# A change to a kernel

A Trainium2 kernel in raw Bass. Each change is traced through the code before it is run; then its result is given, and at the end why.

## The inputs

From the reference program:

~~~python
kernel_name = 'mk_prb_d4_jaxref_r8_f64f32'
~~~

The reference program's inputs, by name, type and shape:

~~~text
L0_attn_x: float32 [8, 512, 128]
L0_attn_Wqkv: float32 [128, 384]
L0_attn_Wproj: float32 [128, 128]
L0_attn_bproj: float32 [128]
L0_attn_q_scale: float32 [8]
L0_attn_k_scale: float32 [8]
L0_ffn_gate_w: float32 [10, 128]
L0_ffn_gate_b: float32 [10]
L0_ffn_expert_w: float32 [8, 128, 128]
L0_ffn_expert_b: float32 [8, 128]
L1_attn_Wq: float32 [64, 128]
L1_attn_bq: float32 [64]
L1_attn_Wk: float32 [64, 128]
L1_attn_bk: float32 [64]
L1_attn_Wv: float32 [64, 128]
L1_attn_bv: float32 [64]
L1_attn_decay: float32 [64]
L1_attn_Wo: float32 [128, 64]
L1_attn_bo: float32 [128]
L1_ffn_gate_w: float32 [8, 128]
L1_ffn_w1: float32 [8, 128, 128]
L1_ffn_w2: float32 [8, 128, 128]
L2_attn_Wq: float32 [512, 128]
L2_attn_Wk: float32 [512, 128]
L2_attn_Wv: float32 [1024, 128]
L2_ffn_w1_w: float32 [512, 128]
L2_ffn_w1_s: float32 [512]
L2_ffn_w2_w: float32 [512, 128]
L2_ffn_w2_s: float32 [512]
L2_ffn_h1_w: float32 [512, 512]
L2_ffn_h1_s: float32 [512]
L2_ffn_h2_w: float32 [512, 512]
L2_ffn_h2_s: float32 [512]
L2_ffn_w3_w: float32 [128, 512]
L2_ffn_w3_s: float32 [128]
L3_attn_xw: float32 [128]
L3_attn_rW: float32 [128, 128]
L3_attn_kW: float32 [128, 128]
L3_attn_vW: float32 [128, 128]
L3_attn_gW: float32 [128, 128]
L3_attn_r_la: float32 [64, 128]
L3_attn_r_lb: float32 [128, 64]
L3_attn_r_ll: float32 [128]
L3_attn_k_la: float32 [64, 128]
L3_attn_k_lb: float32 [128, 64]
L3_attn_k_ll: float32 [128]
L3_attn_v_la: float32 [64, 128]
L3_attn_v_lb: float32 [128, 64]
L3_attn_v_ll: float32 [128]
L3_attn_g_la: float32 [64, 128]
L3_attn_g_lb: float32 [128, 64]
L3_attn_g_ll: float32 [128]
L3_attn_d_la: float32 [64, 128]
L3_attn_d_lb: float32 [128, 64]
L3_attn_d_ll: float32 [128]
L3_attn_ln_w: float32 [8]
L3_attn_ln_b: float32 [8]
L3_attn_oW: float32 [128, 128]
L3_attn_init_state: float32 [16, 8, 8]
L3_attn_u: float32 [128]
L3_ffn_W1: float32 [512, 128]
L3_ffn_b1: float32 [512]
L3_ffn_W2: float32 [128, 512]
L3_ffn_b2: float32 [128]
~~~

## The kernel

This version passes the check below. Parts that the changes do not touch are left out, as marked.

~~~python
from contextlib import ExitStack
import numpy as np
import concourse.bass as bass
from concourse import mybir
F32 = mybir.dt.float32
BF16 = mybir.dt.bfloat16
ALU = mybir.AluOpType
ACT = mybir.ActivationFunctionType
AX_X = mybir.AxisListType.X
B, T, D = 8, 512, 128
NTOK = B * T
P = 128
NBLK = T // P
NT = NTOK // P
# ... lines 15 to 22 left out
H2, R2 = 8, 64
FF = 512
FT = FF // P
# ... lines 26 to 30 left out
def col(a):
    return pad_rows(np.asarray(a, np.float32).reshape(-1, 1))
# ... lines 33 to 37 left out
def constants():
# ... lines 39 to 62 left out
    c["causal"] = (same_chunk & (i[None, :] >= i[:, None])).astype(np.float32)
    c["chunk_of"] = (i[:, None] // C1 == np.arange(P // C1)[None, :]).astype(np.float32)
    same_head = i[:, None] // 8 == i[None, :] // 8
# ... lines 66 to 71 stand in the diff
    k = constants()
    wqkv = f["L0_attn_Wqkv"]
    common = {"mean_all": k["mean_all"], "centre_all": k["centre_all"], "ident": k["ident"], "mean_head": k["mean_head"]}
    first = {
# ... lines 76 to 78 left out
        "qs_col": col(np.tile(f["L0_attn_q_scale"], H0)), "ks_col": col(np.tile(f["L0_attn_k_scale"], H0)),
# ... lines 80 to 85 left out
    second = {
# ... lines 87 to 91 left out
        "decay_col": col(np.tile(f["L1_attn_decay"], 2)), "decay_row": row(f["L1_attn_decay"]),
        "chunk_o_pow": k["chunk_o_pow"], "chunk_v_pow": k["chunk_v_pow"], "causal": k["causal"], "chunk_of": k["chunk_of"],
        "up1": f["L1_ffn_w1"].transpose(2, 0, 1).reshape(P, -1),
# ... lines 95 to 101 stand in the diff
        "w3_2": tiles_of_rows(f["L2_ffn_w3_w"].T),
    }
# ... lines 104 to 110 stand in the diff
    lb = {n: f[f"L3_attn_{n}_lb"].T for n in "rkvgd"}
    vw = f["L3_attn_vW"].T
    spread = (np.arange(P) // 8)[None, :] * 8 + np.arange(8)[:, None]
# ... lines 114 to 123 left out
    fourth = {
# ... lines 125 to 130 left out
        "ln_w": col(np.tile(f["L3_attn_ln_w"], H3)), "ln_b": col(np.tile(f["L3_attn_ln_b"], H3)),
# ... lines 132 to 136 left out
def single(a):
    return a.bitcast(mybir.dt.float32r)
def at(b, n=T):
    return bass.ts(b, n)
# ... lines 141 to 150 left out
def layer_norm(nc, ctx, sh, xc, ps, x_loaded=None):
    mean_done, centred, squared, var_done, rstd_done, normed = (
        ctx.enter_context(nc.semaphore(n))
        for n in ("mean_done", "centred", "squared", "var_done", "rstd_done", "normed"))
    x, xn, w = sh["x"], sh["xn"], sh["common"]
    def ahead(eng, n, first, second, between=None):
# ... lines 157 to 165 left out
    def tensor(pe):
        def mean(b):
# ... lines 168 to 178 left out
    def vector(dve):
        def centre(b):
            dve.wait_ge(mean_done, b + 1)
            nc.vector.tensor_tensor(xc[:, at(b)], x[:, at(b)], ps[:, b, :], ALU.subtract).then_inc(centred, 1)
# ... lines 183 to 186 left out
    def scalar(act):
        def square(b):
            act.wait_ge(centred, b + 1)
            nc.scalar.activation(xn[:, at(b)], xc[:, at(b)], ACT.Square).then_inc(squared, 1)
        def rstd(b):
            act.wait_ge(var_done, b + 1)
            nc.scalar.activation(xn[:, at(b)], ps[:, b, :], ACT.Ln, bias=sh["eps"][:, 0:1])
            act.drain()
            nc.scalar.activation(xn[:, at(b)], xn[:, at(b)], ACT.Exp, scale=-0.5).then_inc(rstd_done, 1)
# ... lines 196 to 200 left out
        last = nc.tensor.matmul(ps[:, t * n:(t + 1) * n], xn[:, t * P:(t + 1) * P], gate, start=True, stop=True)
# ... lines 202 to 217 left out
        for others, before in ((slice(0, e), ALU.is_ge), (slice(e, n), ALU.is_gt)):
# ... lines 219 to 222 left out
def layer0_norm(nc, sh):
    x, xn, w = sh["x"], sh["xn"], sh["w"][0]
    with ExitStack() as ctx:
        xc = ctx.enter_context(nc.sbuf_tensor("n0_xc", [P, NTOK], F32))
        ps = ctx.enter_context(nc.psum_tensor("n0_ps", [P, 8, 512], F32))
        ln_pe, ln_dve, ln_act, _ = layer_norm(nc, ctx, sh, xc, ps, sh["x_loaded"])
# ... lines 229 to 255 left out
    first, second, last = (2 * slot0(("centre1", n)) for n in range(3))
# ... lines 257 to 265 left out
    order = [("qk", 0), ("v", 0), ("ms", 0), ("rep", 0, 0), ("rep", 0, 1)]
# ... lines 267 to 286 left out
        sb = lambda name, shape, dt=F32: ctx.enter_context(nc.sbuf_tensor(name, shape, dt))
        sem = lambda name: ctx.enter_context(nc.semaphore(name))
# ... lines 289 to 292 left out
        probs = [sb(f"probs0_{i}", [P, 4, T]) for i in range(3)]
        qk, sq, inv = sb("qk", [P, 2, T]), sb("sq", [P, 2, T]), sb("inv", [P, 2, T])
        high, low = sb("qk_high", [P, 2, T]), sb("qk_low", [P, 2, T])
        o_sb = sb("o_sb", [P, 4, T])
        nd, rden, on = sb("nd", [P, 2, T]), sb("rden", [P, T]), sb("on", [P, T])
# ... lines 298 to 301 left out
        first = cwb[:, :, :].rearrange("p e t -> p (e t)")[:, 0:NT * E0 * E0].rearrange("p (t e f) -> p t e f", t=NT, e=E0)
# ... lines 303 to 305 left out
        ps_o, ps_y = (sh["ps01"][:, n, :] for n in (BANK_O0, BANK_Y0))
# ... lines 307 to 327 left out
        def empty(eng, use):
            n = turn_of[use]
            if n >= RING0:
                eng.wait_ge(ring_read[n % RING0], n // RING0)
            return ps_ring[:, n % RING0, :, :], ring_done[n % RING0]
        def filled(eng, use):
            n = turn_of[use]
            eng.wait_ge(ring_done[n % RING0], n // RING0 + 1)
            return ps_ring[:, n % RING0, :, :], ring_read[n % RING0]
        def was_read(eng, use):
            n = turn_of[use]
            eng.wait_ge(ring_read[n % RING0], n // RING0 + 1)
# ... lines 340 to 434 left out
            def take_v(b):
                ps, read = filled(dve, ("v", b))
                if b > 1:
                    dve.wait_ge(pv_done, (b - 1) * SETS)
                nc.vector.tensor_copy(v[b % 2][:, :, :, 0:8], ps[:, 0, :].rearrange("p (m h c) -> p m h c", m=NBLK, c=8)
                                      ).then_inc(read, 1)
# ... lines 441 to 760 left out
        sb = lambda name, shape, dt=F32: ctx.enter_context(nc.sbuf_tensor(name, shape, dt))
        sem = lambda name: ctx.enter_context(nc.semaphore(name))
        pr = sb("n1_prob", [P, NT, E1])
        first = sb("n1_first", [P, NT, E1, E1])
# ... lines 765 to 787 left out
        ps = sh["ps01"]
# ... lines 789 to 797 left out
        o_done, o_read, o_ready = sem("o_done1"), sem("o_read1"), sem("o_ready1")
        centred, squared, variance, rstd_done, normed = (sem(n) for n in ("centred1b", "squared1b", "variance1b", "rstd_done1b", "normed1"))
# ... lines 800 to 876 left out
            def centre(b):
                if b - 6 >= SCALED_AHEAD1:
                    pe.wait_ge(normed, b - 6 - SCALED_AHEAD1 + 1)
                nc.tensor.matmul(ps[:, centre_bank1(b), :], sh["common"]["centre_all"], x[:, at(b)], start=True, stop=True).then_inc(centred, 1)
# ... lines 881 to 924 left out
            def square(b):
                act.wait_ge(centred, b - AHEAD1 + 1)
                nc.scalar.activation(xn[:, at(b)], ps[:, centre_bank1(b), :], ACT.Square).then_inc(squared, 1)
            def rstd(b):
                act.wait_ge(variance, b - VARIANCES_AHEAD1 + 1)
                nc.scalar.activation(xn[:, at(b)], ps[:, variance_bank1(b), :], ACT.Ln, bias=sh["eps"][:, 0:1])
                act.drain()
                nc.scalar.activation(xn[:, at(b)], xn[:, at(b)], ACT.Exp, scale=-0.5).then_inc(rstd_done, 1)
# ... lines 933 to 1082 left out
def layer1_experts(nc, sh):
    x, xn, w = sh["x"], sh["xn"], sh["w"][1]
    with ExitStack() as ctx:
        sb = lambda name, shape, dt=F32: ctx.enter_context(nc.sbuf_tensor(name, shape, dt))
        sem = lambda name: ctx.enter_context(nc.semaphore(name))
        score = [sb(f"score{i}", [P, HALF1, T]) for i in range(3)]
        h = sb("h1", [P, HS1, T])
        hs = sb("hs1", [P, 3, T])
        ps_h = ctx.enter_context(nc.psum_tensor("ps_h1", [P, 4, 512], F32))
        ps_y = ctx.enter_context(nc.psum_tensor("ps_y1", [P, 2, 512], F32))
        ps_n = ctx.enter_context(nc.psum_tensor("ps_n2", [P, 2, 512], F32))
        xh, xl = sb("x1_high", [P, 2, T]), sb("x1_low", [P, 2, T])
        up_high, up_low = sh["up1_high"], sh["up1_low"]
        high_ready, xl_ready = sem("high_ready1"), sem("xl_ready1")
# ... lines 1097 to 1126 left out
        def _(pool):
# ... lines 1128 to 1135 left out
        def _(act):
# ... lines 1137 to 1163 left out
        def _(dve):
            def weigh(b, e):
# ... lines 1166 to 1174 left out
                nc.vector.tensor_tensor(hs[:, n % 3, :], h[:, n % HS1, :], score[half % 3][:, i, :], ALU.mult).then_inc(hs_ready, 1)
# ... lines 1176 to 1192 left out
        def _(pe):
            def up(n):
# ... lines 1195 to 1203 left out
                split_products(nc, ps_h[:, n % 4, :], (up_high[:, of], up_low[:, of]), (xh[:, b % 2, :], xl[:, b % 2, :])).then_inc(up_done, 1)
# ... lines 1205 to 1219 left out
            for n in range(LEAD1, B * E1 + LEAD1):
# ... lines 1221 to 1229 left out
                if n == VARIANCE2:
# ... lines 1231 to 1269 stand in the diff
        last = nc.tensor.matmul(out, single(lhsT), single(rhs), start=(start and n == 0), stop=(stop and n == 2))
    return last
def layer2_mix(nc, sh):
    x, w, wh, wl = sh["x"], sh["w"][3], sh["w2_high"], sh["w2_low"]
    ident, mean_all = sh["common"]["ident"], sh["common"]["mean_all"]
    turn_of = {use: n for n, use in enumerate(ring_order2())}
    top_of = {use: n for n, use in enumerate(top_order2())}
    with ExitStack() as ctx:
        sb = lambda name, shape, dt=F32: ctx.enter_context(nc.sbuf_tensor(name, shape, dt))
        sem = lambda name: ctx.enter_context(nc.semaphore(name))
        xc, sq, xb = (sh["xn"][:, at(i)] for i in range(3))
# ... lines 1281 to 1288 stand in the diff
        gate = [(gate_high[:, t, :], gate_low[:, t, :]) for t in range(FT)]
        hidden = {"h1": [(xh, xl), (hid_high, hid_low), gate[0], gate[1]],
                  "h2": [gate[2], gate[3], (xh, xl), (hid_high, hid_low)]}
        half_s1, s12 = sb("half_s1", [P, FT]), sb("s12", [P, FT])
        ones_row = sb("ones_row2", [P, P])
# ... lines 1294 to 1306 stand in the diff
        high_ready = sem("high_ready2")
        tanh_ready, raw_used = sem("tanh_ready2"), sem("raw_used2")
        gate_high_ready, gate_low_ready = sem("gate_high_ready2"), sem("gate_low_ready2")
        hid_ready, hid_high_ready, hid_low_ready = sem("hid_ready2"), sem("hid_high_ready2"), sem("hid_low_ready2")
# ... lines 1311 to 1317 stand in the diff
            n = turn_of[use]
            if n >= RING2:
                eng.wait_ge(ring_read[n % RING2], n // RING2)
            return ps_ring[:, n % RING2, :, :], ring_done[n % RING2]
        def filled(eng, use):
            n = turn_of[use]
            eng.wait_ge(ring_done[n % RING2], n // RING2 + 1)
            return ps_ring[:, n % RING2, :, :], ring_read[n % RING2]
        def was_read(eng, use):
            n = turn_of[use]
            eng.wait_ge(ring_read[n % RING2], n // RING2 + 1)
        def top_empty(eng, use):
            if top_of[use]:
# ... lines 1331 to 1338 stand in the diff
            eng.wait_ge(top_read, top_of[use] + 1)
        @block.sync
        def _(sp):
            sp.dma_start(sh["w"][5].tensor[:, :], sh["w_dram"][5]).then_inc(sh["w_loaded"][5], 16)
            sp.wait_ge(rows_zero, 2)
            for n in range(B * PAIRS):
# ... lines 1345 to 1347 left out
                for j in range(2):
                    sp.dma_start(sh_row[n % 2][64 * j:64 * j + 1, :].rearrange("o (m t) -> o m t", t=P),
                                 rows[NBLK * j:NBLK * j + NBLK, n % 2, :]).then_inc(sh_loaded[n % 2], 16)
        @block.gpsimd
# ... lines 1352 to 1370 stand in the diff
                act.wait_ge(squared, 2 * b - 1)
                nc.scalar.activation(sq[:, :], xc[:, :], ACT.Square).then_inc(squared, 1)
            def rstd(b):
                ps, read = filled(act, ("var", b))
                nc.scalar.activation(sq[:, :], ps[:, 0, :], ACT.Ln, bias=sh["eps"][:, 0:1]).then_inc(read, 1)
# ... lines 1376 to 1383 stand in the diff
                if n >= 2:
                    act.wait_ge(raw_used, n - 1)
# ... lines 1386 to 1394 stand in the diff
                    for j in range(2):
                        t = 2 * i + j
# ... lines 1397 to 1407 stand in the diff
                    act.wait_ge(hid_low_ready, 2 * B * FT)
                nc.scalar.activation(spread3, sh["xn"][:, at(k)], ACT.Square).then_inc(norm3_act, 1)
            def root3(k):
                ps, read = filled(act, ("var3", k))
                nc.scalar.activation(spread3, ps[:, 0, :], ACT.Ln, bias=sh["eps"][:, 0:1]).then_inc(read, 1)
                act.drain()
# ... lines 1414 to 1441 stand in the diff
                ps, read = filled(dve, ("mean", b))
                nc.vector.tensor_tensor(xc[:, :], x[:, at(b)], ps[:, 0, :], ALU.subtract).then_inc(read, 1)
                dve.drain()
                dve.sem_inc(squared, 1)
# ... lines 1446 to 1461 stand in the diff
# ... lines 1462 to 1481 left out
            def maximum(b, p, m):
                n = b * PAIRS + p
                ps, read = top_filled(dve, ("max", b, p, m)) if p < 2 else filled(dve, ("max", b, p, m))
                if m == 0 and n >= 2:
                    filled(dve, ("turn", (n - 2) // PAIRS, (n - 2) % PAIRS))
                nc.vector.reduce_max(negmax[:, n % 2, :, m], ps[:, :, :], AX_X, negate=True).then_inc(read, 1)
            def take_rows(b, p):
                n = b * PAIRS + p
                ps, read = filled(dve, ("turn", b, p))
# ... lines 1491 to 1512 stand in the diff
                nc.vector.scalar_tensor_tensor(x[:, at(b)], ps[:, 0, :], w["s3_2"], x[:, at(b)], ALU.mult, ALU.add).then_inc(read, 1)
            def centre3(k):
# ... lines 1515 to 1519 left out
                nc.vector.tensor_tensor(sh["xn"][:, at(k)], x[:, at(k)], ps[:, 0, :], ALU.subtract).then_inc(read, 1)
# ... lines 1521 to 1525 left out
# ... lines 1526 to 1543 stand in the diff
                take_rows(b, 0)
                maximum(b, 1, 0)
                split_hidden(b, "h2", 0)
                maximum(b, 1, 1)
                maximum(b, 1, 2)
                split_hidden(b, "h2", 1)
# ... lines 1550 to 1573 stand in the diff
            def weight(name, first, n=P):
                return wh[name][:, first:first + n], wl[name][:, first:first + n]
            def average(b, name, of):
                ps, done = empty(pe, (name, b))
                if name == "var":
                    pe.wait_ge(squared, 2 * b)
# ... lines 1580 to 1586 stand in the diff
# ... lines 1587 to 1593 left out
            def gates(b, t):
                ps, done = empty(pe, ("gate", b, t))
# ... lines 1596 to 1606 stand in the diff
# ... lines 1607 to 1639 left out
            def maxima(b, p, m):
# ... lines 1641 to 1648 left out
            def turn_max(b, p):
                n = b * PAIRS + p
                if p < 2:
                    top_was_read(pe, ("max", b, p, NBLK - 1))
                else:
                    was_read(pe, ("max", b, p, NBLK - 1))
                ps, done = empty(pe, ("turn", b, p))
                nc.tensor.transpose(ps[0:2 * NBLK, 0, 0:P], negmax[:, n % 2, :, :].rearrange("p j m -> p (j m)"),
                                    ident).then_inc(done, 1)
            def scores(b, p, m):
# ... lines 1659 to 1664 stand in the diff
# ... lines 1665 to 1667 left out
                for j in range(2):
# ... lines 1669 to 1710 stand in the diff
                maxima(b, 1, 0)
                hide2(b, 1, lambda: maxima(b, 1, 1))
                maxima(b, 1, 2)
                scores(b, 0, 0)
                scores(b, 0, 1)
                down(b, lambda: maxima(b, 1, 3))
# ... lines 1717 to 1741 stand in the diff
# ... lines 1742 to 1744 left out
def ring_order3():
    order = []
# ... lines 1747 to 1752 left out
def layer3_mix(nc, sh):
    x, xn, w, early, second = sh["x"], sh["xn"], sh["w"][4], sh["w"][5], sh["w"][6]
    mean_all, mean_head = sh["common"]["mean_all"], sh["common"]["mean_head"]
    last = B - 1
    turn_of = {use: n for n, use in enumerate(ring_order3())}
    with ExitStack() as ctx:
        sb = lambda name, shape, dt=F32: ctx.enter_context(nc.sbuf_tensor(name, shape, dt))
        sem = lambda name: ctx.enter_context(nc.semaphore(name))
# ... lines 1761 to 1763 left out
        mixed = {n: sb(f"mixed_{n}", [P, T]) for n in "drkgv"}
        r, k, decay = (sb(f"{n}3", [P, 2, T]) for n in ("r", "k", "decay"))
        v, ew = sb("v3", [P, T]), sb("log_decay3", [P, T])
        tg, gate = sb("tg3", [P, T]), sb("gate3", [P, 2, T])
# ... lines 1768 to 1775 left out
        yc, sq, rstd, o = (sb(f"{n}3", [P, T]) for n in ("yc", "sq", "rstd", "o"))
# ... lines 1777 to 1784 left out
        ps_y = ctx.enter_context(nc.psum_tensor("ps_y3", [P, 512], F32))
# ... lines 1786 to 1803 left out
        def empty(eng, use):
            n = turn_of[use]
            if n >= RING3:
                eng.wait_ge(ring_read[n % RING3], n // RING3)
            return ps_ring[:, n % RING3, :], ring_done[n % RING3]
        def filled(eng, use):
            n = turn_of[use]
            eng.wait_ge(ring_done[n % RING3], n // RING3 + 1)
            return ps_ring[:, n % RING3, :], ring_read[n % RING3]
        def was_read(eng, use):
            n = turn_of[use]
            eng.wait_ge(ring_read[n % RING3], n // RING3 + 1)
# ... lines 1816 to 1832 left out
        def _(sp):
# ... lines 1834 to 1840 left out
        def _(pool):
# ... lines 1842 to 1858 left out
            def low_x(a):
                pool.wait_ge(rk_ready, 3 * a + 3)
                nc.gpsimd.tensor_tensor(single(xn_low[:, a % 2, :]), xn[:, at(a)], xn_high[:, a % 2, :], ALU.subtract
                                        ).then_inc(mixed_ready, 1)
# ... lines 1863 to 1932 left out
            def take_v(a):
                ps, read = filled(act, ("v", a))
                if a:
                    act.wait_ge(vu_ready, a)
                nc.scalar.activation(v[:, :], ps, ACT.Copy).then_inc(read, 1)
                act.drain()
                act.sem_inc(v_ready, 1)
# ... lines 1940 to 1980 left out
            def mix(a, name):
                ps, read = filled(dve, ("lb_" + name, a))
                nc.vector.scalar_tensor_tensor(mixed[name][:, :], ps, early[f"ll_{name}"], dx[:, :], ALU.add, ALU.mult).then_inc(read, 1)
                dve.drain()
                dve.sem_inc(mix_ready, 1)
# ... lines 1986 to 2222 left out
def program(nc, x_dram, packs_dram, packs_width, out):
    with ExitStack() as top:
        sem = lambda name: top.enter_context(nc.semaphore(name))
        sb = lambda ctx, name, shape: ctx.enter_context(nc.sbuf_tensor(name, shape, F32))
        sh = {
            "x": sb(top, "x", [P, NTOK]), "xn": sb(top, "xn", [P, NTOK]), "eps": sb(top, "eps", [P, 2]),
            "x_dram": x_dram, "common_dram": packs_dram[0], "w_dram": packs_dram[1:], "w": {},
            "out": out,
            "cw_dram": nc.dram_tensor("combine_by_expert", (E0_TRUE, NTOK), F32, kind="Internal").ap(),
            "score_dram": nc.dram_tensor("score_by_expert", (E1, NTOK), F32, kind="Internal").ap(),
            "x_loaded": [sem("x_loaded0"), sem("x_loaded1")], "common_loaded": sem("common_loaded"), "eps_set": sem("eps_set"),
            "moved": sem("moved"),
            "w_loaded": [sem(f"w_loaded{i}") for i in range(7)],
# ... lines 2236 to 2241 left out
        with ExitStack() as ctx:
# ... lines 2243 to 2245 left out
            sh["ps01"] = both.enter_context(nc.psum_tensor("ps01", [P, 8, 512], F32))
# ... lines 2247 to 2283 left out
~~~

## The check

Each version is built for the chip and then run in the instruction-level simulator with its race detector on. The run must end, and the outputs must be finite and agree with the reference within bounds. A version can fail by a data race, a semaphore race, a deadlock, NaN or inf, wrong values, a read of memory that it has not written, or a refusal by the build. The simulator fills memory that was never written with NaN and refuses most reads of bytes that still belong to an earlier tile.

## Change 1, to the kernel above

~~~diff
--- before.py
+++ after.py
@@ -66,6 +66,9 @@
     c["centre_head"] = np.eye(P, dtype=np.float32) - same_head.astype(np.float32) / 8
     pick = np.stack([same_head * ((i[None, :] % 8 == j) - 1 / 8) for j in range(8)], 1).astype(np.float32)
     c["pick_j"] = pick.reshape(P, -1)
+    less_first = np.eye(P, dtype=np.float32)
+    less_first[0] -= 1
+    c["less_first"] = less_first
     return c
 def packed(v):
     f = {k: np.asarray(a) for k, a in v.items()}
@@ -95,7 +98,7 @@
         "down1": f["L1_ffn_w2"].transpose(2, 0, 1).reshape(P, -1),
     }
     third = {
-        "wq2": f["L2_attn_Wq"].T, "wk2": f["L2_attn_Wk"].T, "wv2": f["L2_attn_Wv"].T,
+        "wq2": f["L2_attn_Wq"].T, "wk2": f["L2_attn_Wk"].T,
         "w1_2": f["L2_ffn_w1_w"].T, "w2_2": f["L2_ffn_w2_w"].T,
         "h1_2": tiles_of_rows(f["L2_ffn_h1_w"].T),
         "h2_2": tiles_of_rows(f["L2_ffn_h2_w"].T),
@@ -104,7 +107,7 @@
     third_whole = {
         "s1_2": f["L2_ffn_w1_s"].reshape(FT, P).T, "s2_2": f["L2_ffn_w2_s"].reshape(FT, P).T,
         "sh1_2": f["L2_ffn_h1_s"].reshape(FT, P).T, "sh2_2": f["L2_ffn_h2_s"].reshape(FT, P).T,
-        "s3_2": col(f["L2_ffn_w3_s"]),
+        "s3_2": col(f["L2_ffn_w3_s"]), "wv2": f["L2_attn_Wv"].T, "less_first": k["less_first"],
     }
     z = np.zeros((P, P), np.float32)
     la = {n: f[f"L3_attn_{n}_la"].T for n in "rkvgd"}
@@ -1231,39 +1234,44 @@
                     pe.wait_ge(norm2_taken, SQUARED2)
                     nc.tensor.matmul(ps_n[:, 1, :], sh["common"]["mean_all"], root2, start=True, stop=True).then_inc(norm2_done, 1)
 RING2 = 3
+EXPED2 = 3
 PAIRS = H2 // 2
-HALVES = 2 * 2
+HIGHS2 = 4 + 1 + PAIRS * NBLK
+LOWS2 = 2 + PAIRS * NBLK
 def ring_order2():
-    order = []
+    order = [("fold",)]
     for b in range(B):
         for t in range(FT):
-            order += [("gate", b, t), ("qk"[t % 2], b, t // 2), ("v", b, t)]
-        order += [("h1", b, 0), ("h1", b, 1), ("h2", b, 0), ("turn", b, 0), ("h2", b, 1), ("score", b, 0, 0), ("score", b, 0, 1),
+            order += [("gate", b, t), ("qk"[t % 2], b, t // 2)]
+        order.append(("turn_x", b))
+        if b:
+            order += [("out", b - 1, PAIRS - 1, 0), ("out", b - 1, PAIRS - 1, 1)]
+        order.append(("h1", b, 0))
+        if b:
+            order.append(("att", b - 1))
+        order += [("h1", b, 1), ("h2", b, 0), ("turn", b, 0), ("h2", b, 1), ("score", b, 0, 0), ("score", b, 0, 1),
                   ("y", b), ("score", b, 0, 2), ("score", b, 0, 3), ("turn", b, 1)]
-        if b + 1 < B:
-            order.append(("mean", b + 1))
         for p in range(PAIRS):
-            for s in range(HALVES):
-                if p + 1 < PAIRS and s < 3:
-                    order.append(("score", b, p + 1, s))
-                    if s == 2:
-                        order.append(("score", b, p + 1, 3))
-                        if p + 2 < PAIRS:
-                            order.append(("turn", b, p + 2))
-                if p + 2 < PAIRS and s < 2:
-                    order += [("max", b, p + 2, 2 * s), ("max", b, p + 2, 2 * s + 1)]
-                if b + 1 < B and s == 2 and p == 1:
-                    order.append(("var", b + 1))
-                if b == B - 1 and 2 * p + s // 2 < B - 1:
-                    order.append(("mean3" if s % 2 == 0 else "var3", 2 * p + s // 2))
-    return order
+            for m in range(NBLK):
+                if p + 1 < PAIRS:
+                    order.append(("score", b, p + 1, m))
+                if p + 2 < PAIRS and m < 2:
+                    order += [("max", b, p + 2, 2 * m), ("max", b, p + 2, 2 * m + 1)]
+                if p + 2 < PAIRS and m == 2:
+                    order.append(("turn", b, p + 2))
+                if p and m in (1, 2):
+                    order.append(("out", b, p - 1, m - 1))
+                if b + 1 < B and m == 3 and p < 2:
+                    order.append((("mean", "var")[p], b + 1))
+                if b == B - 1 and 2 * p + m // 2 < B - 1:
+                    order.append(("mean3" if m % 2 == 0 else "var3", 2 * p + m // 2))
+    return order + [("out", B - 1, PAIRS - 1, 0), ("out", B - 1, PAIRS - 1, 1), ("att", B - 1)]
 def top_order2():
     order = []
     for b in range(B):
-        if b:
-            order.append(("att", b - 1))
         order += [("max", b, p, m) for p in range(2) for m in range(NBLK)]
-    return order + [("att", B - 1)]
+        order += [("mixed", b, p) for p in range(PAIRS)]
+    return order
 def split_products(nc, out, a, b, start=True, stop=True):
     terms = ((a[1], b[0]), (a[0], b[1]), (a[0], b[0]))
     for n, (lhsT, rhs) in enumerate(terms):
@@ -1281,8 +1289,11 @@
         xh, xl = sb("xh2", [P, T]), sb("xl2", [P, T])
         high = {n: sb(f"{n}_high2", [P, PAIRS, T]) for n in "qk"}
         low = {n: sb(f"{n}_low2", [P, PAIRS, T]) for n in "qk"}
-        v = sb("v2", [P, NBLK, H2, D + 1])
-        probs = sb("probs2", [P, 2, NBLK, 2, T])
+        xt_high, xt_low = sb("xt_high2", [P, NBLK, D]), sb("xt_low2", [P, NBLK, D])
+        fold = sb("fold2", [P, H2, D + 1])
+        mixed = w["wv2"].rearrange("p (j n) -> p j n", n=T)
+        exped = sb("exped2", [P, EXPED2, 2, T])
+        probs_high, probs_low = sb("probs_high2", [P, NBLK, 2, T]), sb("probs_low2", [P, NBLK, 2, T])
         gate_high, gate_low = sb("gate_high2", [P, FT, T]), sb("gate_low2", [P, FT, T])
         th, raw = (sh["xn"][:, at(i, 2 * T)].rearrange("p (t n) -> p t n", n=T) for i in (2, 3))
         hid_high, hid_low = sb("hid_high2", [P, T]), sb("hid_low2", [P, T])
@@ -1294,13 +1305,13 @@
         negmax = sb("negmax2", [P, 2, 2, NBLK])
         rows = sb("shift_rows2", [2 * NBLK, 2, P])
         sh_row = [sb(f"shift_row2_{i}", [P, T]) for i in range(2)]
-        rden = sb("rden2", [P, 2, 2])
+        rden = sb("rden2", [P, 2, 2, 2])
         att = sb("att2", [P, NBLK, D])
         ps_ring = ctx.enter_context(nc.psum_tensor("ps_ring2", [P, RING2, 2, 512], F32))
         ps_o = ctx.enter_context(nc.psum_tensor("ps_o2", [P, 2, 512], F32))
         ring_done = [sem(f"ring2_done{i}") for i in range(RING2)]
         ring_read = [sem(f"ring2_read{i}") for i in range(RING2)]
-        ones_ready, scales_ready, v_ones = sem("ones_ready2"), sem("scales_ready2"), sem("v_ones2")
+        ones_ready, scales_ready = sem("ones_ready2"), sem("scales_ready2")
         rows_zero = sem("rows_zero2")
         squared, rstd_ready = sem("squared2"), sem("rstd_ready2")
         xh_ready, xl_ready = sem("xh_ready2"), sem("xl_ready2")
@@ -1311,7 +1322,7 @@
         norm3_dve, norm3_act = sem("norm3_dve"), sem("norm3_act")
         spread3 = sh["xn"][:, at(B - 1)]
         sh_loaded = [sem("sh_loaded2_0"), sem("sh_loaded2_1")]
-        o_done, o_read = sem("o_done2"), sem("o_read2")
+        low_ready, values_done = sem("low_ready2"), sem("values_done2")
         top_done, top_read = sem("top_done2"), sem("top_read2")
         block = ctx.enter_context(nc.Block())
         def empty(eng, use):
@@ -1331,8 +1342,13 @@
                 eng.wait_ge(top_read, top_of[use])
             return ps_o, top_done
         def top_filled(eng, use):
-            eng.wait_ge(top_done, top_of[use] + 1)
+            _, b, p, m = use
+            eng.wait_ge(top_done, (2 * b + p) * NBLK + m + 1)
             return ps_o, top_read
+        def tile_of(b, p, m):
+            return (b * PAIRS + p) * NBLK + m
+        def low_count(b, p, m):
+            return b * LOWS2 + 2 + p * NBLK + m + 1
         def hid_raw(t):
             return (th if t < 2 else raw)[:, t % 2, :]
         def top_was_read(eng, use):
@@ -1352,19 +1368,32 @@
         def _(pool):
             for i in range(2):
                 nc.gpsimd.memset(sh_row[i][:, :], 0.0).then_inc(rows_zero, 1)
-            nc.gpsimd.memset(v[:, :, :, D:D + 1], 1.0).then_inc(v_ones, 1)
-            for b in range(B):
+            def low_x(b):
                 pool.wait_ge(xh_ready, b + 1)
                 nc.gpsimd.tensor_tensor(single(xl[:, :]), xb[:, :], xh[:, :], ALU.subtract).then_inc(xl_ready, 1)
+            low_x(0)
+            for b in range(B):
                 for t in range(FT):
                     pool.wait_ge(gate_high_ready, b * FT + t + 1)
                     nc.gpsimd.tensor_tensor(single(gate_low[:, t, :]), raw[:, t % 2, :], gate_high[:, t, :], ALU.subtract
                                             ).then_inc(gate_low_ready, 1)
+                for n, name in enumerate("qk"):
+                    was_read(pool, (name, b, 1))
+                    nc.gpsimd.tensor_tensor(single(low[name][:, 2:4, :]), exped[:, n, :, :], high[name][:, 2:4, :], ALU.subtract
+                                            ).then_inc(low_ready, 1)
                 for n, name in enumerate(("h1", "h2")):
                     for t in range(FT):
                         pool.wait_ge(hid_high_ready, (2 * b + n) * FT + t + 1)
                         nc.gpsimd.tensor_tensor(single(hidden[name][t][1][:, :]), hid_raw(t), hidden[name][t][0][:, :], ALU.subtract
                                                 ).then_inc(hid_low_ready, 1)
+                for p in range(PAIRS):
+                    for m in range(NBLK):
+                        n = tile_of(b, p, m)
+                        pool.wait_ge(high_ready, b * HIGHS2 + 5 + p * NBLK + m + 1)
+                        nc.gpsimd.tensor_tensor(single(probs_low[:, m, :, :]), exped[:, n % EXPED2, :, :], probs_high[:, m, :, :],
+                                                ALU.subtract).then_inc(low_ready, 1)
+                if b + 1 < B:
+                    low_x(b + 1)
         @block.scalar
         def _(act):
             def square(b):
@@ -1376,8 +1405,12 @@
                 act.drain()
                 nc.scalar.activation(sq[:, :], sq[:, :], ACT.Exp, scale=-0.5).then_inc(rstd_ready, 1)
             def take_high(b, name, i):
-                ps, _ = filled(act, (name, b, i))
+                ps, read = filled(act, (name, b, i))
                 nc.scalar.activation(single(high[name][:, 2 * i:2 * i + 2, :]), ps, ACT.Copy).then_inc(high_ready, 1)
+                if i:
+                    if b:
+                        act.wait_ge(low_ready, b * LOWS2)
+                    nc.scalar.activation(exped[:, "qk".index(name), :, :], ps, ACT.Copy).then_inc(read, 1)
             def tanh(b, t):
                 ps, _ = filled(act, ("gate", b, t))
                 n = b * FT + t
@@ -1386,9 +1419,19 @@
                 if b and t < 2:
                     act.wait_ge(hid_low_ready, (2 * b - 1) * FT + t + 1)
                 nc.scalar.activation(th[:, t % 2, :], ps[:, 0, :], ACT.Tanh, scale=half_s1[:, t:t + 1]).then_inc(tanh_ready, 1)
-            def take_v(b, m):
-                ps, read = filled(act, ("v", b, m))
-                nc.scalar.activation(v[:, m, :, 0:D], ps.rearrange("p a (h d) -> p (a h) d", d=D), ACT.Copy).then_inc(read, 1)
+            def take_fold():
+                ps, read = filled(act, ("fold",))
+                nc.scalar.activation(fold[:, :, 0:D], ps.rearrange("p a (h d) -> p (a h) d", d=D), ACT.Copy).then_inc(read, 1)
+            def turned_high(b):
+                ps, _ = filled(act, ("turn_x", b))
+                nc.scalar.activation(single(xt_high[:, :, 1:D]), ps[:, 0, :].rearrange("p (m d) -> p m d", d=D)[:, :, 1:D], ACT.Copy
+                                     ).then_inc(high_ready, 1)
+            def take_mixed(b, p):
+                act.wait_ge(values_done, tile_of(b, p, NBLK - 1) + 1)
+                if b or p:
+                    before = b * PAIRS + p - 1
+                    filled(act, ("out", before // PAIRS, before % PAIRS, 1))
+                nc.scalar.activation(mixed, ps_o[:, :, :], ACT.Copy).then_inc(top_read, 1)
             def gelu(b, n, scale):
                 for i in range(2):
                     ps, read = filled(act, (n, b, i))
@@ -1397,11 +1440,18 @@
                         act.wait_ge(hid_low_ready if n == "h2" else gate_low_ready, (2 * b * FT if n == "h2" else b * FT) + t + 1)
                         nc.scalar.activation(hid_raw(t), ps[:, j, :], ACT.Gelu, scale=w[scale][:, t:t + 1]).then_inc(hid_ready, 1)
             def exponent(b, p, m):
-                n = b * PAIRS + p
-                if n >= 2:
-                    act.wait_ge(o_done, (n - 1) * HALVES)
+                n = tile_of(b, p, m)
+                behind = n - EXPED2
+                if behind >= b * PAIRS * NBLK:
+                    act.wait_ge(low_ready, low_count(b, (behind // NBLK) % PAIRS, behind % NBLK))
+                else:
+                    act.wait_ge(low_ready, b * LOWS2 + 2)
                 ps, read = filled(act, ("score", b, p, m))
-                nc.scalar.activation(probs[:, n % 2, m, :, :], ps, ACT.Exp).then_inc(read, 1)
+                nc.scalar.activation(exped[:, n % EXPED2, :, :], ps, ACT.Exp).then_inc(read, 1)
+                was_read(act, ("score", b, p, m))
+                if n >= NBLK:
+                    act.wait_ge(values_done, n - NBLK + 1)
+                nc.scalar.activation(single(probs_high[:, m, :, :]), exped[:, n % EXPED2, :, :], ACT.Copy).then_inc(high_ready, 1)
             def square3(k):
                 act.wait_ge(norm3_dve, 2 * k + 1)
                 if k == 0:
@@ -1414,28 +1464,27 @@
                 nc.scalar.activation(spread3, spread3, ACT.Exp, scale=-0.5).then_inc(norm3_act, 1)
             act.wait_ge(sh["w_loaded"][3], 16)
             act.wait_ge(scales_ready, 1)
+            take_fold()
             for b in range(B):
                 for t in range(FT):
                     tanh(b, t)
                     take_high(b, "qk"[t % 2], t // 2)
-                    take_v(b, t)
+                turned_high(b)
                 gelu(b, "h1", "sh1_2")
                 gelu(b, "h2", "sh2_2")
                 nc.scalar.preload_act_table_set("natural_log_exp_and_others")
                 for m in range(NBLK):
                     exponent(b, 0, m)
-                if b + 1 < B:
-                    square(b + 1)
                 for p in range(PAIRS):
-                    for s in range(HALVES):
-                        if p + 1 < PAIRS and s < 3:
-                            exponent(b, p + 1, s)
-                            if s == 2:
-                                exponent(b, p + 1, 3)
-                        if b + 1 < B and s == 2 and p == 1:
-                            rstd(b + 1)
-                        if b == B - 1 and 2 * p + s // 2 < B - 1:
-                            (root3 if s % 2 else square3)(2 * p + s // 2)
+                    for m in range(NBLK):
+                        if b + 1 < B and m == 0 and p in (1, 2):
+                            (square, rstd)[p - 1](b + 1)
+                        if m == 3:
+                            take_mixed(b, p)
+                        if p + 1 < PAIRS:
+                            exponent(b, p + 1, m)
+                        if b == B - 1 and 2 * p + m // 2 < B - 1:
+                            (root3 if m % 2 else square3)(2 * p + m // 2)
         @block.vector
         def _(dve):
             def centre(b):
@@ -1446,16 +1495,20 @@
             def normed(b):
                 dve.wait_ge(rstd_ready, b)
                 dve.wait_ge(xl_ready, b)
-                filled(dve, ("v", b - 1, 3))
+                filled(dve, ("turn_x", b - 1))
                 nc.vector.tensor_tensor(xb[:, :], xc[:, :], sq[:, :], ALU.mult)
                 dve.drain()
                 nc.vector.tensor_copy(single(xh[:, :]), xb[:, :]).then_inc(xh_ready, 1)
             def take_low(b, name, i):
-                n = b * 4 + 2 * i + "qk".index(name)
-                dve.wait_ge(high_ready, n + 1)
+                dve.wait_ge(high_ready, b * HIGHS2 + 2 * i + "qk".index(name) + 1)
                 ps, read = filled(dve, (name, b, i))
                 nc.vector.tensor_tensor(single(low[name][:, 2 * i:2 * i + 2, :]), ps, high[name][:, 2 * i:2 * i + 2, :],
                                         ALU.subtract).then_inc(read, 1)
+            def turned_low(b):
+                dve.wait_ge(high_ready, b * HIGHS2 + 5)
+                ps, read = filled(dve, ("turn_x", b))
+                nc.vector.tensor_tensor(single(xt_low[:, :, 1:D]), ps[:, 0, :].rearrange("p (m d) -> p m d", d=D)[:, :, 1:D],
+                                        xt_high[:, :, 1:D], ALU.subtract).then_inc(read, 1)
             def split_hidden(b, name, i):
                 n = (2 * b + ("h1", "h2").index(name)) * FT
                 ps, read = filled(dve, (name, b, i))
@@ -1491,22 +1544,21 @@
                 if n >= 2:
                     dve.wait_ge(sh_loaded[n % 2], 32 * (n // 2))
                 nc.vector.tensor_copy(single(rows[:, n % 2, :]), ps[0:2 * NBLK, 0, 0:P]).then_inc(read, 1)
-            def normalise(b, h, i):
-                n = (b * H2 + h) * 2 + i
-                dve.wait_ge(o_done, n + 1)
-                o = ps_o[:, i, 0:2 * (D + 1)].rearrange("p (m d) -> p m d", d=D + 1)
-                nc.vector.reciprocal(rden[:, i, :], o[:, :, D])
-                dve.drain()
-                for k in range(2):
-                    m = 2 * i + k
-                    if h == 0:
-                        last = nc.vector.tensor_scalar(att[:, m, :], o[:, k, 0:D], rden[:, i, k:k + 1], None, ALU.mult)
+            def normalise(b, p, j):
+                ps, read = filled(dve, ("out", b, p, j))
+                o = ps[:, :, 0:2 * (D + 1)].rearrange("p i (k d) -> p i k d", d=D + 1)
+                nc.vector.reciprocal(rden[:, j, :, :], o[:, :, :, D])
+                dve.drain()
+                for m in range(NBLK):
+                    i, k = m // 2, m % 2
+                    if p == 0 and j == 0:
+                        last = nc.vector.tensor_scalar(att[:, m, :], o[:, i, k, 0:D], rden[:, j, i, k:k + 1], None, ALU.mult)
                     else:
-                        last = nc.vector.scalar_tensor_tensor(att[:, m, :], o[:, k, 0:D], rden[:, i, k:k + 1], att[:, m, :],
+                        last = nc.vector.scalar_tensor_tensor(att[:, m, :], o[:, i, k, 0:D], rden[:, j, i, k:k + 1], att[:, m, :],
                                                               ALU.mult, ALU.add)
-                last.then_inc(o_read, 1)
+                last.then_inc(read, 1)
             def add_attention(b):
-                ps, read = top_filled(dve, ("att", b))
+                ps, read = filled(dve, ("att", b))
                 nc.vector.tensor_tensor(x[:, at(b)], x[:, at(b)], ps[:, 0, :], ALU.add).then_inc(read, 1)
             def add_hidden(b):
                 ps, read = filled(dve, ("y", b))
@@ -1526,18 +1578,26 @@
             nc.vector.tensor_copy(single(xh[:, :]), xb[:, :]).then_inc(xh_ready, 1)
             dve.wait_ge(sh["w_loaded"][3], 16)
             nc.vector.tensor_scalar(half_s1[:, :], w["s1_2"], 0.5, None, ALU.mult)
+            nc.vector.tensor_copy(single(xt_high[:, :, 0]), sh["eps"][:, 1:2].broadcast_to([P, NBLK]))
+            nc.vector.tensor_scalar(single(xt_low[:, :, 0]), sh["eps"][:, 1:2].broadcast_to([P, NBLK]), 0.0, None, ALU.mult)
+            nc.vector.tensor_copy(fold[:, :, D], ident[:, 0:1].broadcast_to([P, H2]))
             nc.vector.tensor_copy(single(ones_row[:, :]), sh["eps"][:, 1:2].broadcast_to([P, P])).then_inc(ones_ready, 1)
             dve.drain()
             nc.vector.tensor_tensor(s12[:, :], half_s1[:, :], w["s2_2"], ALU.mult).then_inc(scales_ready, 1)
             for b in range(B):
                 for t in range(FT):
                     take_gate(b, t)
-                    take_low(b, "qk"[t % 2], t // 2)
-                    if b and t == 0:
-                        add_attention(b - 1)
+                    if t < 2:
+                        take_low(b, "qk"[t % 2], t // 2)
+                turned_low(b)
+                if b:
+                    normalise(b - 1, PAIRS - 1, 0)
+                    normalise(b - 1, PAIRS - 1, 1)
                 maximum(b, 0, 0)
                 maximum(b, 0, 1)
                 split_hidden(b, "h1", 0)
+                if b:
+                    add_attention(b - 1)
                 maximum(b, 0, 2)
                 maximum(b, 0, 3)
                 split_hidden(b, "h1", 1)
@@ -1550,24 +1610,25 @@
                 maximum(b, 1, 3)
                 add_hidden(b)
                 take_rows(b, 1)
-                if b + 1 < B:
-                    centre(b + 1)
                 for p in range(PAIRS):
-                    for s in range(HALVES):
-                        normalise(b, 2 * p + s // 2, s % 2)
-                        if p + 2 < PAIRS and s < 2:
-                            maximum(b, p + 2, 2 * s)
-                            maximum(b, p + 2, 2 * s + 1)
-                        if p + 2 < PAIRS and s == 2:
+                    for m in range(NBLK):
+                        if p + 2 < PAIRS and m < 2:
+                            maximum(b, p + 2, 2 * m)
+                            maximum(b, p + 2, 2 * m + 1)
+                        if p + 2 < PAIRS and m == 2:
                             take_rows(b, p + 2)
-                        if b + 1 < B and s == 3 and p == 1:
-                            normed(b + 1)
-                        if b == B - 1 and s % 2 == 0:
-                            k = 2 * p + s // 2
+                        if p and m in (1, 2):
+                            normalise(b, p - 1, m - 1)
+                        if b + 1 < B and m == 3 and p in (0, 2):
+                            (centre if p == 0 else normed)(b + 1)
+                        if b == B - 1 and m % 2 == 0:
+                            k = 2 * p + m // 2
                             if k:
                                 scale3(k - 1)
                             if k < B - 1:
                                 centre3(k)
+            normalise(B - 1, PAIRS - 1, 0)
+            normalise(B - 1, PAIRS - 1, 1)
             add_attention(B - 1)
         @block.tensor
         def _(pe):
@@ -1580,7 +1641,7 @@
                 nc.tensor.matmul(ps[:, 0, :], mean_all, of, start=True, stop=True).then_inc(done, 1)
             def mean3(k):
                 ps, done = empty(pe, ("mean3", k))
-                top_was_read(pe, ("att", k))
+                was_read(pe, ("att", k))
                 nc.tensor.matmul(ps[:, 0, :], mean_all, x[:, at(k)], start=True, stop=True).then_inc(done, 1)
             def spread_mean3(k):
                 ps, done = empty(pe, ("var3", k))
@@ -1596,11 +1657,16 @@
                 for j, name in enumerate(("w1_2", "w2_2")):
                     last = split_products(nc, ps[:, j, :], weight(name, t * P), (xh[:, :], xl[:, :]))
                 last.then_inc(done, 1)
-            def values(b, m):
-                ps, done = empty(pe, ("v", b, m))
-                tokens = slice(m * P, (m + 1) * P)
+            def fold_first():
+                pe.wait_ge(sh["w_loaded"][3], 16)
+                ps, done = empty(pe, ("fold",))
                 for j in range(2):
-                    last = split_products(nc, ps[:, j, :], (xh[:, tokens], xl[:, tokens]), weight("wv2", j * T, T))
+                    last = nc.tensor.matmul(ps[:, j, :], w["less_first"], w["wv2"][:, j * T:(j + 1) * T], start=True, stop=True)
+                last.then_inc(done, 1)
+            def turn_x(b):
+                ps, done = empty(pe, ("turn_x", b))
+                for m in range(NBLK):
+                    last = nc.tensor.transpose(ps[:, 0, m * P:(m + 1) * P], xb[:, m * P:(m + 1) * P], ident)
                 last.then_inc(done, 1)
             def hide1(b, i, between):
                 ps, done = empty(pe, ("h1", b, i))
@@ -1659,6 +1725,8 @@
                 n = b * PAIRS + p
                 if m == 0:
                     pe.wait_ge(sh_loaded[n % 2], 32 * (n // 2 + 1))
+                    if p == 2:
+                        pe.wait_ge(low_ready, b * LOWS2 + 2)
                 ps, done = empty(pe, ("score", b, p, m))
                 keys = slice(m * P, (m + 1) * P)
                 for i, (lhsT, rhs) in enumerate(((low["k"], high["q"]), (high["k"], low["q"]), (high["k"], high["q"]))):
@@ -1669,42 +1737,49 @@
                     last = nc.tensor.matmul(ps[:, j, :], single(ones_row[head_rows(j), :]), single(sh_row[n % 2][head_rows(j), :]),
                                             start=False, stop=True)
                 last.then_inc(done, 1)
-            def times_v(b, p, s):
-                j, i = s // 2, s % 2
-                h = 2 * p + j
-                n = (b * H2 + h) * 2 + i
-                if s == 0:
-                    for m in range(NBLK):
-                        was_read(pe, ("score", b, p, m))
+            def mix(b, p, m):
+                if m == 0:
                     if p == 0:
-                        was_read(pe, ("v", b, NBLK - 1))
-                        top_was_read(pe, ("max", b, 1, NBLK - 1))
-                if n >= 2:
-                    pe.wait_ge(o_read, n - 1)
-                for k in range(2):
-                    queries = slice((2 * i + k) * P, (2 * i + k + 1) * P)
-                    for m in range(NBLK):
-                        last = nc.tensor.matmul(ps_o[:, i, k * (D + 1):(k + 1) * (D + 1)], probs[:, (b * PAIRS + p) % 2, m, j, queries],
-                                                v[:, m, h, :], start=(m == 0), stop=(m == NBLK - 1))
-                last.then_inc(o_done, 1)
+                        was_read(pe, ("turn_x", b))
+                    top_empty(pe, ("mixed", b, p))
+                pe.wait_ge(low_ready, low_count(b, p, m))
+                for n, (lhsT, rhs) in enumerate(((xt_low, probs_high), (xt_high, probs_high), (xt_high, probs_low))):
+                    for j in range(2):
+                        last = nc.tensor.matmul(ps_o[:, j, :], single(lhsT[:, m, :]), single(rhs[:, m, j, :]),
+                                                start=(m == 0 and n == 0), stop=(m == NBLK - 1 and n == 2))
+                last.then_inc(values_done, 1)
+            def project_mixed(b, p, j):
+                ps, done = empty(pe, ("out", b, p, j))
+                if j == 0:
+                    if b == 0 and p == 0:
+                        was_read(pe, ("fold",))
+                    pe.wait_ge(top_read, top_of[("mixed", b, p)] + 1)
+                for m in range(NBLK):
+                    first = (m % 2) * (D + 1)
+                    last = nc.tensor.matmul(ps[:, m // 2, first:first + D + 1], mixed[:, j, m * P:(m + 1) * P], fold[:, 2 * p + j, :],
+                                            start=True, stop=True)
+                last.then_inc(done, 1)
             def turn_attention(b):
-                ps, done = top_empty(pe, ("att", b))
-                pe.wait_ge(o_read, (b + 1) * H2 * 2)
+                ps, done = empty(pe, ("att", b))
+                was_read(pe, ("out", b, PAIRS - 1, 1))
                 for m in range(NBLK):
                     last = nc.tensor.transpose(ps[:, 0, m * P:(m + 1) * P], att[:, m, :], ident)
                 last.then_inc(done, 1)
+            fold_first()
             pe.wait_ge(ones_ready, 1)
-            pe.wait_ge(v_ones, 1)
             for b in range(B):
                 pe.wait_ge(xl_ready, b + 1)
                 for t in range(FT):
                     gates(b, t)
                     project(b, "qk"[t % 2], t // 2)
-                    if b and t == 0:
-                        turn_attention(b - 1)
-                    values(b, t)
+                turn_x(b)
+                if b:
+                    project_mixed(b - 1, PAIRS - 1, 0)
+                    project_mixed(b - 1, PAIRS - 1, 1)
                 hide1(b, 0, lambda: maxima(b, 0, 0))
                 maxima(b, 0, 1)
+                if b:
+                    turn_attention(b - 1)
                 hide1(b, 1, lambda: maxima(b, 0, 2))
                 maxima(b, 0, 3)
                 hide2(b, 0, lambda: turn_max(b, 0))
@@ -1717,25 +1792,24 @@
                 scores(b, 0, 2)
                 scores(b, 0, 3)
                 turn_max(b, 1)
-                if b + 1 < B:
-                    average(b + 1, "mean", x[:, at(b + 1)])
                 for p in range(PAIRS):
-                    for s in range(HALVES):
-                        times_v(b, p, s)
-                        if p + 1 < PAIRS and s < 3:
-                            scores(b, p + 1, s)
-                            if s == 2:
-                                scores(b, p + 1, 3)
-                                if p + 2 < PAIRS:
-                                    turn_max(b, p + 2)
-                        if p + 2 < PAIRS and s < 2:
-                            maxima(b, p + 2, 2 * s)
-                            maxima(b, p + 2, 2 * s + 1)
-                        if b + 1 < B and s == 2:
-                            if p == 1:
-                                average(b + 1, "var", sq[:, :])
-                        if b == B - 1 and 2 * p + s // 2 < B - 1:
-                            (spread_mean3 if s % 2 else mean3)(2 * p + s // 2)
+                    for m in range(NBLK):
+                        mix(b, p, m)
+                        if p + 1 < PAIRS:
+                            scores(b, p + 1, m)
+                        if p + 2 < PAIRS and m < 2:
+                            maxima(b, p + 2, 2 * m)
+                            maxima(b, p + 2, 2 * m + 1)
+                        if p + 2 < PAIRS and m == 2:
+                            turn_max(b, p + 2)
+                        if p and m in (1, 2):
+                            project_mixed(b, p - 1, m - 1)
+                        if b + 1 < B and m == 3 and p < 2:
+                            average(b + 1, ("mean", "var")[p], (x[:, at(b + 1)], sq[:, :])[p])
+                        if b == B - 1 and 2 * p + m // 2 < B - 1:
+                            (spread_mean3 if m % 2 else mean3)(2 * p + m // 2)
+            project_mixed(B - 1, PAIRS - 1, 0)
+            project_mixed(B - 1, PAIRS - 1, 1)
             turn_attention(B - 1)
 FF_WEIGHTS = ("W1_3", "W2_3")
 RING3 = 4
~~~

### Trace

**Step 1. The hunks in order.**
- constants: adds `less_first` (identity with row 0 reduced by 1).
- packs: `wv2` moves from `third` to `third_whole`, together with `less_first`.
- order tables: `fold`, `turn_x`, `out` and ring-held `att` are new. `top_order2` is now 8 `max` plus 4 `mixed` per b. HIGHS2=21, LOWS2=18.
- buffers: `v` and `probs` go. `xt_high/low`, `fold`, `exped`, `probs_high/low` come, `mixed` lies over `wv2`, and `rden` grows.
- semaphores: `low_ready` and `values_done` replace `o_done`, `o_read`, `v_ones`. `top_filled` gets a formula.
- Pool: subtracts the lows of q/k half 1 and of the probabilities; `low_x` moves.
- ACT: `take_high`, `take_fold`, `turned_high`, `take_mixed`, `exponent`.
- DVE: `turned_low`, new `normalise`, constants.
- PE: `fold_first`, `turn_x`, `mix`, `project_mixed`, `turn_attention`.

**Step 2. Is the algebra right?** `less_first[0] -= 1` makes row 0 equal to [0,-1,...,-1]. With it as lhsT, the output row i≥1 is wv[i]-wv[0], and row 0 is 0. `xb` is a centred block times rstd, so x_0 = -sum of the others, and sum x_i(wv_i - wv_0) over i≥1 gives the old value. Column 0 of `xt_high` is one and of `xt_low` zero, so row 0 of the mix is the softmax denominator. `fold[:, :, D]` is `ident[:,0:1]`, which picks row 0. The result equals the old one up to rounding. The three split terms (low·high, high·high, high·low) match the form of `split_products`.

**Step 3. Counts of `high_ready`.** ACT adds 4 (q0,k0,q1,k1), 1 (`turned_high`) and 16 per b, which is 21. `take_low` for k0, b=1, waits 21+0+1+1=23, the second increment. `turned_low` waits b*21+5. Pool waits b*21+5+4p+m+1. All agree. Could the unprinted body of `maxima` wait on `high_ready` with the old stride? Those lines are left out, so nothing rests on them.

**Step 4. Counts of `low_ready`.** Pool adds 2 and 16 per b, in order. `low_count(b,p,m)` = 18b+2+4p+m+1 fits. The last is 18*7+18=144.

**Step 5. `exped`, three slots.** In b=0, n=0,1,2 wait `b * LOWS2 + 2` = 2, so Pool has finished slots 0 and 1. n=3 waits low_count(0,0,0)=3, and slot 0 is free. At n=16 (b=1), behind=13<16 leads to a wait for 20. Every tile of b=0 was covered by `act.wait_ge(low_ready, b * LOWS2)`=18 before the q/k copies. The second ACT instruction reads what the first wrote, and `was_read(act, ("score", b, p, m))` waits on that first instruction's completion semaphore.

**Step 6. Does `high[...][:, 2:4]` get overwritten while Pool reads it?** The write in `take_high` stands before the `b * LOWS2` wait. The preceding block's exponents already waited (b-1)*18+2, which covers Pool's two q/k reads. Pool's own `was_read(pool, (name, b, 1))` is met by the later of two in-order ACT copies, so `high` is complete too. PE reads `low` 2:4 first at p=2, behind the new `pe.wait_ge(low_ready, b * LOWS2 + 2)`. The removed DVE reading has its ring increment replaced by ACT's, one per use.

**Step 7. Probability buffers.** `probs_high[:, m]` for n=4 waits values_done≥1, the mix of tile 0. Pool overwrites `probs_low[:, m]` only after that `high_ready`, so it inherits the order. The mix waits for its low count, after both halves exist.

**Step 8. `ps_o` and the top semaphores.** Per b: 8 max then 4 mixed, so `top_of[("mixed",b,p)]`=12b+8+p. `top_done` is incremented only by the maxima: (2b+p)*4+m+1 gives 8 for the last of b=0 and 9 for the first of b=1, correct. `top_read` is incremented by DVE and ACT, but each use waits for every earlier read through `top_empty`, so the increments come in one forced order. For b=1 the first maximum needs 12, given by `take_mixed(0,3)`.

**Step 9. Accumulation flags.** In `mix`, `start` is set only at m=0,n=0 for each j, each in its own bank; matmuls between the tiles go to ring banks. The Trainium skill's PSUM page says a first-matmul flag clears a whole bank's bits, not data. In `project_mixed` two 129-column outputs share a bank, each with `start=True`, but neither accumulates further, so both survive. 258 columns fit in 512.

**Step 10. `mixed` over `wv2`.** `fold_first` reads it on PE before any mix, and `take_mixed(0,0)` waits values_done≥4, which follows. Later calls wait `filled(act, ("out", ..., 1))`, the last reader. `project_mixed` waits top_of+1 before reading. `fold` columns 0:D are guarded by `was_read(pe, ("fold",))`. Column D and the xt columns precede the `ones_ready` instruction on DVE.

**Step 11. `xt` and `xb`.** PE reads `xb` after xl_ready≥b+1, and `normed(b+1)` waits `filled(dve, ("turn_x", b))`. ACT and DVE overwrite `xt` only after turn_x(b), which follows all mixes of b-1 on PE; matmuls complete in program order by the skill's TensorE page. `xh` becomes a hidden buffer only after h1 is filled, which is later than its last reading.

**Step 12. Ring order against PE.** For p=1: score(2,0), max(3,0), max(3,1); score(2,1), max(3,2), max(3,3), out(0,0); score(2,2), turn(3), out(0,1); score(2,3), var. PE issues the same. Start of b: turn_x, out, out, h1 0, att, h1 1 agrees. The tail out, out, att agrees.

**Step 13. Is there a cycle?** PE mix(b,1,0) needs `take_mixed(b,0)`, which stands before exponent(b,1,3) on ACT and needs only mix(b,0,3), already issued. `take_mixed(b,1)` needs out(b,0,1), issued at p=1,m=2, before mix(b,1,3). PE's att(b-1) needs normalise(b-1,3,1), which DVE does before maximum(b,0,0); the turn(b,0) slot needs att's read, done before maximum(b,0,2). For b=7, square3(2p+1) waits centre3, whose mean3 PE issues at m=2 before waiting on m=3 work. No cycle results.

**Step 14. `normalise`.** `rden[:, j]` is written, drained, then read. `att` from the preceding call is followed by a reciprocal and a drain before reuse. PE's transpose waits for the last read, and the next block's first write follows out(b+1,0,0).

**Step 15. Space.** Removed: 32768+16512=49280 bytes. Added: 4096+4128+12288+32768=53280, plus 16 for `rden`: net 4016. The whole pack grows by 4608; the split copies of the third pack lose 4096 each if sized by it. The total cannot be formed, as the allocations are left out. PSUM stays at 6+2 banks.

**Step 16. Weighing.** No printed line yields a fault. The riskiest new access is the q/k use of `exped` and the moved low subtraction, closed by `pe.wait_ge(low_ready, b * LOWS2 + 2)` and by ACT's `b * LOWS2` wait. Remaining doubt lies in unprinted space and in `maxima`. The forecast is a pass.

Verdict before the run: it passes the check (chance of passing: 80 in 100).

### Result

The version passed the check. It also gave the right result on a Trainium2 chip.

## Why change 1 passed

A near version failed with a data race:

~~~text
RaceCondition: Single-core race (core 0)
WRITE(rden2) without proper synchronization with prior op READ(rden2) which is DVE instruction #570, but this WRITE is only synchronized with DVE instructions through #569.
Prior Instruction I-7877 : DVE TensorScalarPtr out=[dt.float32@att2_set:[[512, 128], [1, 128]]] in=[dt.float32@ps_ring2_set:[[3072, 128], [1, 128]], dt.float32@rden2_set:[[4, 128], [1, 1]], dt.float32@att2_set:[[512, 128], [1, 128]]] op0=AluOpType.mult reverse0=False op1=AluOpType.add reverse1=False apply_transpose=False is_tensor_scalar_addr=False is_scalar_tensor_tensor=True is_tensor_tensor_scan=False negate_second_output=False 
[cut]
~~~

From that version to this one:

~~~diff
--- before.py
+++ after.py
@@ -1306,5 +1306,5 @@
         rows = sb("shift_rows2", [2 * NBLK, 2, P])
         sh_row = [sb(f"shift_row2_{i}", [P, T]) for i in range(2)]
-        rden = sb("rden2", [P, 2, 2])
+        rden = sb("rden2", [P, 2, 2, 2])
         att = sb("att2", [P, NBLK, D])
         ps_ring = ctx.enter_context(nc.psum_tensor("ps_ring2", [P, RING2, 2, 512], F32))
@@ -1548,12 +1548,12 @@
                 ps, read = filled(dve, ("out", b, p, j))
                 o = ps[:, :, 0:2 * (D + 1)].rearrange("p i (k d) -> p i k d", d=D + 1)
-                nc.vector.reciprocal(rden[:, :, :], o[:, :, :, D])
+                nc.vector.reciprocal(rden[:, j, :, :], o[:, :, :, D])
                 dve.drain()
                 for m in range(NBLK):
                     i, k = m // 2, m % 2
                     if p == 0 and j == 0:
-                        last = nc.vector.tensor_scalar(att[:, m, :], o[:, i, k, 0:D], rden[:, i, k:k + 1], None, ALU.mult)
+                        last = nc.vector.tensor_scalar(att[:, m, :], o[:, i, k, 0:D], rden[:, j, i, k:k + 1], None, ALU.mult)
                     else:
-                        last = nc.vector.scalar_tensor_tensor(att[:, m, :], o[:, i, k, 0:D], rden[:, i, k:k + 1], att[:, m, :],
+                        last = nc.vector.scalar_tensor_tensor(att[:, m, :], o[:, i, k, 0:D], rden[:, j, i, k:k + 1], att[:, m, :],
                                                               ALU.mult, ALU.add)
                 last.then_inc(read, 1)
~~~

The place most easily broken is the reuse of `rden` by successive `normalise` calls on DVE. In `normalise(b - 1, PAIRS - 1, 0)` then `normalise(b - 1, PAIRS - 1, 1)`, the second reciprocal is the next DVE instruction after the first call's multiply-adds. Nothing between them waits for those reads: `filled` waits for the PE product, and the only `dve.drain()` comes after the reciprocal.

The near version wrote `rden[:, :, :]` in both calls. Its message names that write against DVE instruction #570, a multiply-add reading `rden2` and writing `att2`, with ordering only through #569. The message does not print the writing instruction; the next call's reciprocal is the likely one, since it is the only writer of `rden`.

Here `nc.vector.reciprocal(rden[:, j, :, :], ...)` alternates between two disjoint four-element halves, because every call order is j=0, j=1. The drain inside the intervening call finishes the older reads before the same half is written again. That drain also orders each call's `att` updates after the previous call's.

The rule comes from the message: a DVE overwrite must be ordered after an earlier DVE read of the same bytes, and queue order alone does not satisfy the checker. The Trainium skill's measurements concern read-after-write without a wait. What the near version would do on a chip was not run.

The trace in hindsight. The forecast was right. Recounted: 21 and 18 increments per block, 144 at the end, 12 top reads per block, 53280 bytes added against 49280 removed plus 16 for `rden`, net 4016. Step 14 came closest to the deciding place but followed `rden` only within one call ("written, drained, then read"); it applied the intervening drain to `att` and never asked about the next reciprocal overwriting `rden` while earlier reads were open. Steps 5 to 8, 10 and 11 closed the other reuses with the right waits. Doubts over the unprinted body of `maxima` (step 3) and over the space total (step 15) rested on left-out lines; the pass settles that neither breaks the build or the check.

To carry over. When a DVE helper writes a small scratch, drains, then reads it, and two calls can run back to back, check the second call's write against the first call's last reads. A drain placed after the write does not cover them unless the scratch alternates.
